# A change to a kernel

A Trainium2 kernel in raw Bass. Each change is traced through the code before it is run; then its result is given, and at the end why.

## The inputs

From the reference program:

~~~python
kernel_name = 'mk_seq_postln_d1_jaxref_r8_fe7d10'
~~~

The reference program's inputs, by name, type and shape:

~~~text
L0_attn_x: float32 [2, 1024, 128]
L0_attn_W_in: float32 [128, 512]
L0_attn_conv_w: float32 [256, 1, 4]
L0_attn_conv_b: float32 [256]
L0_attn_W_x: float32 [256, 32]
L0_attn_W_dt: float32 [256, 256]
L0_attn_b_dt: float32 [256]
L0_attn_A_log: float32 [16]
L0_attn_D: float32 [256]
L0_attn_W_out: float32 [256, 128]
L0_ffn_w_g: float32 [128, 8]
L0_ffn_c_fc: float32 [8, 128, 512]
L0_ffn_c_proj: float32 [8, 512, 128]
~~~

## The kernel

This version passes the check below. Parts that the changes do not touch are left out, as marked.

~~~python
from contextlib import ExitStack
import numpy as np
import concourse.bass as bass
from concourse import mybir
from concourse.alu_op_type import AluOpType as ALU
F32 = mybir.dt.float32
BF16 = mybir.dt.bfloat16
U32 = mybir.dt.uint32
ACT = mybir.ActivationFunctionType
AX = mybir.AxisListType
P = 128
BATCH, SEQ, D_MODEL = 2, 1024, 128
D_INNER, D_STATE, D_CONV = 256, 16, 4
TOKENS = BATCH * SEQ
DT = D_INNER // P
CH = 512
NCH = SEQ // CH
NQ = TOKENS // CH
TILES = TOKENS // P
TPC = CH // P
PAD = D_CONV - 1
N_EXP, TOP_K, D_HID = 8, 2, 512
HT = D_HID // P
NEG_INF = -1000000000.0
CAPACITY = int(TOP_K * 1.25 * TOKENS / N_EXP)
CAPACITY += CAPACITY % 2
SLOT_TILES = CAPACITY // P
assert SLOT_TILES * P == CAPACITY
SLOTS = N_EXP * CAPACITY
ROW = D_MODEL + 2
ROW_TO, ROW_WEIGHT = D_MODEL, D_MODEL + 1
RESULTS = TOP_K * TOKENS
NOWHERE = 4 * RESULTS
CLEARS = 8
PAIRS = N_EXP // 2
HALF = CAPACITY // 2
RUNS = TOP_K * TILES
EPS = 1e-05
UNITS = NCH * DT
class Tally:
    def __init__(self):
        self.n = 0
    def up(self, k=1):
        self.n += k
        return self.n
def layer_program(nc, x, W_in, channel_values, W_x, W_dt, A_log, W_out, w_g, c_fc, c_proj, out):
    with ExitStack() as ctx:
        def sb(name, shape, dt=F32):
            return ctx.enter_context(nc.sbuf_tensor(name, shape, dt))
        def sem(name):
            return ctx.enter_context(nc.semaphore(name))
        slot_rows = nc.dram_tensor("slot_rows", [SLOTS, ROW], F32, kind="Internal").ap()
        result_rows = nc.dram_tensor("result_rows", [RESULTS, D_MODEL], F32, kind="Internal").ap()
# ... lines 54 to 91 left out
        x1 = sent[:, 0, :, 0:D_MODEL]
        final = x_tok
        stats = sb("stats", [P, TILES, 6])
        moments = sb("moments", [P, TILES, 2])
        log_var = sb("log_var", [P, TILES])
        rstd = sb("rstd", [P, TILES])
        newton = sb("newton", [P, TILES])
        expert_number = sb("expert_number", [P, N_EXP])
        logits = sb("logits", [P, TILES, N_EXP])
        mean_logits = sb("mean_logits", [P, TILES // BATCH, N_EXP])
        sorted_logits = sb("sorted_logits", [P, TILES, N_EXP])
        sorted_experts = sb("sorted_experts", [P, TILES, N_EXP], U32)
        expert = sb("expert", [P, TOP_K, TILES])
        chosen = sb("chosen", [P, BATCH, TOP_K, TILES // BATCH, N_EXP], BF16)
        peak = sb("peak", [P, TILES])
        above = sb("above", [P, TOP_K + 1, TILES])
        exps = sb("exps", [P, TOP_K + 1, TILES])
        denom = sb("denom", [P, TILES])
        weight = sb("weight", [P, TOP_K, TILES])
# ... lines 111 to 125 left out
        result_weight = sb("result_weight", [P, 2, SLOT_TILES])
        x1_chan = x_chan
        hidden = [t[:, :, :].rearrange("p a b -> p (a b)")[:, 0:HT * CAPACITY].rearrange("p (h s) -> p h s", h=HT)
                  for t in (u, dt)]
        rows_chan = product[:, :, :, :].rearrange("p a b c -> p a (b c)")[:, :, 0:CAPACITY]
        rows_out = state[:, :, :, :].rearrange("p a b (j d) -> p a (b j) d", d=D_MODEL)[:, :, 0:SLOT_TILES, :]
        results = dtu[:, :, :].rearrange("p k (j d) -> p (k j) d", d=D_MODEL)
        psum = ctx.enter_context(nc.psum_tensor("psum", [P, 8, CH], F32))
        Y_BANK, A_BANK, B_BANK, C_BANK = 0, 4, 6, 7
        BC_BANK = [B_BANK, C_BANK, B_BANK, Y_BANK + 3]
        DT_BANK = [A_BANK, A_BANK, A_BANK, Y_BANK + 1]
# ... lines 137 to 165 left out
        dve_step = sem("dve_step")
# ... lines 167 to 173 left out
        scanned = sem("scanned")
        product_ready = sem("product_ready")
        summed = sem("summed")
        y_first_ready = sem("y_first_ready")
        gated = sem("gated")
        out_projected = sem("out_projected")
        residual_ready = sem("residual_ready")
        moments_ready = sem("moments_ready")
        rstd_ready = sem("rstd_ready")
        rstd_refined = sem("rstd_refined")
        first_x1_ready = sem("first_x1_ready")
        second_x1_ready = sem("second_x1_ready")
        w_g_summed = sem("w_g_summed")
        w_g_sum_copied = sem("w_g_sum_copied")
        x1_turned = sem("x1_turned")
        x1_chan_ready = sem("x1_chan_ready")
        logits_ready = sem("logits_ready")
        above_ready = sem("above_ready")
        exps_ready = sem("exps_ready")
        chosen_ready = sem("chosen_ready")
        ranks_counted = sem("ranks_counted")
# ... lines 195 to 207 left out
        proj_done = sem("proj_done")
        rows_out_ready = sem("rows_out_ready")
# ... lines 210 to 212 left out
        results_loaded = [sem(f"results_loaded{g}") for g in range(NQ)]
        sent_copied = sem("sent_copied")
        sent_tagged = sem("sent_tagged")
        moments2_ready = sem("moments2_ready")
        rstd2_ready = sem("rstd2_ready")
        out_ready = sem("out_ready")
        out_stored = sem("out_stored")
        block = ctx.enter_context(nc.Block())
        x_rows = x.rearrange("b (j p) d -> p (b j) d", p=P)
        out_rows = out.rearrange("b (j p) d -> p (b j) d", p=P)
        LAST = BATCH * D_STATE - 1
        GROUPS = TILES // TPC
        HALF_TILES = TILES // BATCH
        COUNTS = TOP_K * HALF_TILES * N_EXP
        @block.sync
        def _(sp):
            for q in range(NQ):
                sp.dma_start(x_tok[:, TPC * q:TPC * (q + 1), :], x_rows[:, TPC * q:TPC * (q + 1), :]).then_inc(x_loaded[q], 16)
                if q == 0:
                    sp.dma_start(w_in_sb[:, :], W_in).then_inc(w_in_loaded, 16)
            sp.dma_start(w_out_sb[:, :, :], W_out.rearrange("(t p) m -> p t m", p=P)).then_inc(w_late_loaded, 16)
            sp.dma_start(w_g_sb[:, :], w_g).then_inc(w_late_loaded, 16)
            sp.wait_ge(blanks_made, 2)
            blank_slots = slot_rows.rearrange("(g p r) d -> g p (r d)", g=CLEARS, p=P)
            blank_results = result_rows.rearrange("(g p r) d -> g p (r d)", g=CLEARS, p=P)
            for g in range(CLEARS):
                sp.dma_start(blank_slots[g], blank[:, :, :].rearrange("p r d -> p (r d)")).then_inc(rows_cleared, 16)
                sp.dma_start(blank_results[g], zeros[:, :]).then_inc(rows_cleared, 16)
            def load_first(g, i):
                sp.dma_start(fc_sb[:, i, :], c_fc[bass.ds(2 * g + i, 1), :, :].rearrange("e p m -> p (e m)")).then_inc(fc_loaded[i], 16)
            def load_second(g, i):
                sp.dma_start(proj_sb[:, i, :, :],
                             c_proj[bass.ds(2 * g + i, 1), :, :].rearrange("e (h p) m -> p (e h) m", p=P)).then_inc(proj_loaded[i], 16)
            def load_rows(g, i):
                sp.dma_start(rows_in[:, i, :, :],
                             slot_rows[bass.ds((2 * g + i) * CAPACITY, CAPACITY), :].rearrange("(s p) d -> p s d", p=P)).then_inc(rows_loaded[i], 16)
            for i in range(2):
                load_first(0, i)
                load_second(0, i)
            sp.wait_ge(scattered, 16 * RUNS)
            for i in range(2):
                load_rows(0, i)
            with sp.Fori(1, PAIRS) as g:
                for i in range(2):
                    e = 2 * g + i
                    sp.wait_ge(rows_turned, e - 1)
                    sp.wait_ge(tags_copied, e - 1)
                    load_rows(g, i)
                    sp.wait_ge(fc_done, HT * (e - 1))
                    load_first(g, i)
                    sp.wait_ge(proj_done, e - 1)
                    load_second(g, i)
            for i in range(2):
                sp.wait_ge(results_sent[i], 16 * SLOT_TILES * PAIRS)
            in_order = result_rows.rearrange("(k j p) d -> p (k j) d", k=TOP_K, p=P)
            for g in range(GROUPS):
                for k in range(TOP_K):
                    at = slice(k * TILES + TPC * g, k * TILES + TPC * (g + 1))
                    sp.dma_start(results[:, at, :], in_order[:, at, :]).then_inc(results_loaded[g], 16)
            for g in range(GROUPS):
                sp.wait_ge(out_ready, TPC * (g + 1))
                sp.dma_start(out_rows[:, TPC * g:TPC * (g + 1), :], final[:, TPC * g:TPC * (g + 1), :]).then_inc(out_stored, 16)
            sp.wait_ge(out_stored, 16 * GROUPS)
        @block.tensor
        def _(pe):
# ... lines 278 to 294 left out
            def project_bc(q):
                for k in range(DT):
                    last = nc.tensor.matmul(psum[:, BC_BANK[q], :], w_x4[:, k, :, :].rearrange("p a b -> p (a b)"),
                                            u[:, k, q * CH:(q + 1) * CH], start=(k == 0), stop=(k == DT - 1))
                last.then_inc(bc_projected, 1)
            def project_dt(q, r):
                for k in range(DT):
                    last = nc.tensor.matmul(psum[:, DT_BANK[q] + r, :], w_dt_sb[:, k, r * P:(r + 1) * P],
                                            u[:, k, q * CH:(q + 1) * CH], start=(k == 0), stop=(k == DT - 1))
                last.then_inc(dt_projected, 1)
# ... lines 305 to 346 left out
            def add_to_y(i, c):
                for d in range(DT):
                    pe.wait_ge(product_ready, UNITS * i + DT * c + d + 1)
                    nc.tensor.matmul(psum[:, Y_BANK + DT * c + d, :], ident[:, :], product[:, c, d, :],
                                     start=False, stop=True, skip_group_check=True).then_inc(summed, 1)
            def start_y(b, c, channels=range(DT)):
                for d in channels:
                    t = b * SEQ + c * CH
                    nc.tensor.matmul(psum[:, Y_BANK + DT * c + d, :], diag_d[:, d, :], u[:, d, t:t + CH],
                                     start=True, stop=True, skip_group_check=True)
# ... lines 357 to 403 left out
            OUT_BANKS = [B_BANK, C_BANK, Y_BANK, Y_BANK + 1]
# ... lines 405 to 455 left out
            def turn_rows(g, i):
                e = 2 * g + i
                pe.wait_ge(rows_loaded[i], 16 * (g + 1))
                if not (isinstance(e, int) and e == 0):
                    pe.wait_ge(rows_chan_ready, e)
                for s in range(SLOT_TILES):
                    last = nc.tensor.transpose(psum[:, s // TPC, (s % TPC) * P:(s % TPC + 1) * P], rows_in[:, i, s, 0:D_MODEL], ident[:, :])
                last.then_inc(rows_turned, 1)
            def first_layer(g, i):
                e = 2 * g + i
                first = isinstance(e, int) and e == 0
                pe.wait_ge(fc_loaded[i], 16 * (g + 1))
                pe.wait_ge(rows_chan_ready, e + 1)
                for h in range(HT):
                    if not (first and h < 2):
                        pe.wait_ge(hidden_ready, HT * e + h - 1)
                    for s in range(2):
                        last = nc.tensor.matmul(psum[:, 2 + 2 * (h % 2) + s, 0:HALF], fc_sb[:, i, h * P:(h + 1) * P],
                                                rows_chan[:, i, s * HALF:(s + 1) * HALF], start=True, stop=True)
                    last.then_inc(fc_done, 1)
            def second_layer(g, i):
                e = 2 * g + i
                pe.wait_ge(proj_loaded[i], 16 * (g + 1))
                pe.wait_ge(hidden_ready, HT * (e + 1))
                if not (isinstance(e, int) and e == 0):
                    pe.wait_ge(rows_out_ready, e)
                for s in range(SLOT_TILES):
                    for h in range(HT):
                        last = nc.tensor.matmul(psum[:, 6 + s // TPC, (s % TPC) * P:(s % TPC + 1) * P], hidden[i][:, h, s * P:(s + 1) * P],
                                                proj_sb[:, i, h, :], start=(h == 0), stop=(h == HT - 1))
                last.then_inc(proj_done, 1)
            pe.wait_ge(ranks_taken, 2)
            turn_rows(0, 0)
            first_layer(0, 0)
            turn_rows(0, 1)
            def expert_pair(g):
                first_layer(g, 1)
                turn_rows(g + 1, 0)
                second_layer(g, 0)
                first_layer(g + 1, 0)
# ... lines 496 to 504 left out
        def _(act):
# ... lines 506 to 515 left out
            def add_dt_bias(q):
                for d in range(DT):
                    act.wait_ge(dt_projected, DT * q + d + 1)
                    nc.scalar.activation(dt[:, d, q * CH:(q + 1) * CH], psum[:, DT_BANK[q] + d, :], ACT.Identity,
                                         bias=b_dt_sb[:, d:d + 1]).then_inc(dt_raw_ready, 1)
            act.preload_act_table(ACT.Silu)
            act.wait_ge(pick_made, 1)
# ... lines 523 to 592 left out
            def decays(i, b, chunks=range(NCH)):
                n = i - D_STATE * b
                first = isinstance(i, int) and i == 0
                for c in chunks:
                    if first:
                        act.wait_ge(dt_ready, DT * (c + 1))
                    for d in range(DT):
# ... lines 600 to 602 left out
                        nc.scalar.activation(psum[:, A_BANK + d, :], dt[:, d, t:t + CH], ACT.Exp,
                                             scale=a_neg[:, DT * c + d, bass.ds(n, 1)]).then_inc(decay_ready, 1)
                    act.wait_ge(c_spread, NCH * i + c + 1)
                    if not first:
                        act.wait_ge(product_ready, UNITS * (i - 1) + DT * (c + 1))
# ... lines 608 to 616 left out
            with act.Fori(4, D_STATE) as i:
                decays(i, 0)
            act.wait_ge(dt_ready, DT * NQ)
            decays(D_STATE, 1)
            for c in range(NCH):
                for d in range(DT):
                    act.wait_ge(summed, UNITS * (D_STATE - 1) + DT * c + d + 1)
                    nc.scalar.activation(y_first[:, c, d, :], psum[:, Y_BANK + DT * c + d, :], ACT.Copy).then_inc(y_first_ready, 1)
                decays(D_STATE + 1, 1, [c])
            with act.Fori(D_STATE + 2, 2 * D_STATE) as i:
                decays(i, 1)
            def inverse_root(tiles, ready, value, done):
                act.wait_ge(ready, value)
                nc.scalar.activation(log_var[:, tiles], moments[:, tiles, 1], ACT.Ln, scale=-2.0).then_inc(act_step, 1)
                act.wait_ge(act_step, step.up())
                nc.scalar.activation(rstd[:, tiles], log_var[:, tiles], ACT.Exp, scale=-0.5).then_inc(done, 1)
            for b in range(BATCH):
                half = slice(HALF_TILES * b, HALF_TILES * (b + 1))
                for g in range(NCH * b, NCH * (b + 1)):
                    act.wait_ge(x1_turned, g + 1)
                    nc.scalar.activation(x1_chan[:, g * CH:(g + 1) * CH], psum[:, A_BANK + g % 2, :], ACT.Copy).then_inc(x1_chan_ready, 1)
                inverse_root(half, moments_ready, b + 1, rstd_ready)
                for g in range(NCH * b, NCH * (b + 1)):
                    act.wait_ge(second_x1_ready if b else first_x1_ready, TPC * (g - NCH * b + 1))
                    tiles = slice(TPC * g, TPC * (g + 1))
                    nc.scalar.activation(sent[:, 1, tiles, 0:D_MODEL], sent[:, 0, tiles, 0:D_MODEL], ACT.Copy).then_inc(sent_copied, 1)
                act.wait_ge(above_ready, 2 * (b + 1))
                nc.scalar.activation(exps[:, :, half], above[:, :, half], ACT.Exp).then_inc(exps_ready, 1)
            act.preload_act_table(ACT.Gelu)
            def activate_hidden(g, i):
                e = 2 * g + i
                first = isinstance(g, int) and g == 0
                if not first:
                    act.wait_ge(proj_done, e - 1)
                for h in range(HT):
                    act.wait_ge(fc_done, HT * e + h + 1)
                    nc.scalar.activation(hidden[i][:, h, :].rearrange("p (s k) -> p s k", s=2),
                                         psum[:, 2 + 2 * (h % 2):4 + 2 * (h % 2), 0:HALF], ACT.Gelu).then_inc(hidden_ready, 1)
            for i in range(2):
                activate_hidden(0, i)
            with act.Fori(1, PAIRS) as g:
                for i in range(2):
                    activate_hidden(g, i)
            act.preload_act_table_set("natural_log_exp_and_others")
            for g in range(GROUPS):
                inverse_root(slice(TPC * g, TPC * (g + 1)), moments2_ready, g + 1, rstd2_ready)
        @block.gpsimd
        def _(gp):
            step = Tally()
            nc.gpsimd.memset(ident[:, :], 0.0).then_inc(ident_made, 1)
            gp.wait_ge(ident_made, 1)
            nc.gpsimd.affine_select(out=ident[:, :], in_=ident[:, :], compare_op=ALU.not_equal, fill=1.0, base=0,
                                    pattern=[[-1, P]], channel_multiplier=1).then_inc(ident_made, 1)
            nc.gpsimd.memset(pick[:, :], 0.0).then_inc(gp_step, 1)
            for base in (0, 64, 96):
                gp.wait_ge(gp_step, step.up())
                nc.gpsimd.affine_select(out=pick[:, :], in_=pick[:, :], compare_op=ALU.not_equal, fill=1.0, base=-base,
                                        pattern=[[-1, 2 * D_STATE]], channel_multiplier=1).then_inc(pick_made if base == 96 else gp_step, 1)
            nc.gpsimd.memset(upto[:, :], 1.0).then_inc(gp_step, 1)
            gp.wait_ge(gp_step, step.up())
            nc.gpsimd.affine_select(out=upto[:, :], in_=upto[:, :], compare_op=ALU.is_ge, fill=0.0, base=0,
                                    pattern=[[1, P]], channel_multiplier=-1).then_inc(gp_step, 1)
            nc.gpsimd.memset(ones[:, :], 1.0).then_inc(gp_step, 1)
            nc.gpsimd.memset(ones_wide[:, :], 1.0).then_inc(gp_step, 1)
            nc.gpsimd.iota(expert_number[:, :], pattern=[[1, N_EXP]], base=0, channel_multiplier=0,
                           allow_small_or_imprecise_dtypes=True).then_inc(gp_step, 1)
            nc.gpsimd.memset(run_totals[:, :, :, :], 0.0).then_inc(gp_step, 1)
            nc.gpsimd.memset(run_keep[:, :, :, :], 1.0).then_inc(gp_step, 1)
            gp.wait_ge(gp_step, step.up(6))
            nc.gpsimd.memset(run_keep[:, :, :, 0:1], 0.0).then_inc(consts_made, 1)
            nc.gpsimd.memset(blank[:, :, :], 0.0).then_inc(gp_step, 1)
            gp.wait_ge(gp_step, step.up())
            nc.gpsimd.memset(blank[:, :, ROW_TO:ROW_TO + 1], float(NOWHERE)).then_inc(blanks_made, 1)
            nc.gpsimd.memset(zeros[:, :], 0.0).then_inc(blanks_made, 1)
            nc.gpsimd.iota(sent[:, :, :, ROW_TO], pattern=[[TOKENS, TOP_K], [P, TILES]], base=0, channel_multiplier=1,
                           allow_small_or_imprecise_dtypes=True).then_inc(sent_tagged, 1)
            gp.wait_ge(vectors_loaded, 16 * 2)
            for d in range(DT):
                nc.gpsimd.tensor_tensor(diag_d[:, d, :], ident[:, :], d_sb[:, d:d + 1].to_broadcast([P, P]), ALU.mult).then_inc(diag_ready, 1)
            def times_u(q):
                for d in range(DT):
                    gp.wait_ge(dt_ready, DT * q + d + 1)
                    at = slice(q * CH, (q + 1) * CH)
                    nc.gpsimd.tensor_tensor(dtu[:, d, at], dt[:, d, at], u[:, d, at], ALU.mult).then_inc(dtu_ready, 1)
            for q in range(NCH):
                times_u(q)
            def products(i):
                first = isinstance(i, int) and i == 0
                for c in range(NCH):
                    gp.wait_ge(c_ready, NCH * i + c + 1)
                    gp.wait_ge(scanned, UNITS * i + DT * (c + 1))
                    if not first:
                        gp.wait_ge(summed, UNITS * (i - 1) + DT * (c + 1))
                    nc.gpsimd.tensor_tensor(product[:, c, :, :], state[:, c, :, :],
                                            c_wide[:, c, :].unsqueeze(1).to_broadcast([P, DT, CH]), ALU.mult).then_inc(product_ready, DT)
            products(0)
            products(1)
            times_u(NCH)
            with gp.Fori(2, BATCH * D_STATE) as i:
                products(i)
            gp.wait_ge(rows_cleared, 16 * 2 * CLEARS)
            gp.wait_ge(sent_tagged, 1)
            def scatter(k, j):
                gp.indirect_dma_start(out=slot_rows, out_offset=bass.IndirectOffsetOnAxis(ap=scatter_at[:, k, j:j + 1], axis=0),
                                      in_=sent[:, k, j, :], in_offset=None, bounds_check=SLOTS - 1,
                                      oob_is_err=False).then_inc(scattered, 16)
            gp.wait_ge(rstd_refined, 1)
            for j in range(HALF_TILES):
                if j % TPC == 0:
                    gp.wait_ge(x1_turned, j // TPC + 1)
                nc.gpsimd.tensor_scalar(x1[:, j, :], x1[:, j, :], moments[:, j, 0:1], rstd[:, j:j + 1],
                                        ALU.subtract, ALU.mult).then_inc(first_x1_ready, 1)
            gp.wait_ge(slots_ready, 2)
            gp.wait_ge(first_x1_ready, HALF_TILES)
            gp.wait_ge(sent_copied, NCH)
            for j in range(HALF_TILES):
                scatter(1, j)
            gp.wait_ge(scattered, 16 * HALF_TILES)
            for j in range(HALF_TILES):
                scatter(0, j)
            gp.wait_ge(slots_ready, 4)
            gp.wait_ge(second_x1_ready, HALF_TILES)
            gp.wait_ge(sent_copied, GROUPS)
            for k in range(TOP_K):
                for j in range(HALF_TILES, TILES):
                    scatter(k, j)
            for g in range(PAIRS):
                for i in range(2):
                    gp.wait_ge(rows_out_ready, 2 * g + i + 1)
                    for s in range(SLOT_TILES):
                        gp.indirect_dma_start(out=result_rows, out_offset=bass.IndirectOffsetOnAxis(ap=result_at[:, i, s:s + 1], axis=0),
                                              in_=rows_out[:, i, s, :], in_offset=None, bounds_check=RESULTS - 1,
                                              oob_is_err=False).then_inc(results_sent[i], 16)
        @block.vector
        def _(dve):
            step = Tally()
            for b in range(BATCH):
                nc.vector.memset(x_in[:, :, b, 0:PAD], 0.0).then_inc(pads_made, 1)
            def copy_x(q):
                dve.wait_ge(x_turned, q + 1)
                nc.vector.tensor_copy(x_chan[:, q * CH:(q + 1) * CH], psum[:, C_BANK, :]).then_inc(x_chan_ready, 1)
            def convolve(q):
                b, c = divmod(q, NCH)
                for d in range(DT):
                    dve.wait_ge(x_in_ready, DT * q + d + 1)
                    nc.vector.tensor_scalar(u[:, d, q * CH:(q + 1) * CH], x_in[:, d, b, c * CH:(c + 1) * CH],
                                            conv_w_sb[:, d, 0:1], conv_b_sb[:, d:d + 1], ALU.mult, ALU.add).then_inc(dve_step, 1)
                for k in range(1, D_CONV):
                    first = step.up(DT) - DT
                    for d in range(DT):
                        dve.wait_ge(dve_step, first + d + 1)
                        part = u[:, d, q * CH:(q + 1) * CH]
                        nc.vector.scalar_tensor_tensor(part, x_in[:, d, b, c * CH + k:(c + 1) * CH + k], conv_w_sb[:, d, k:k + 1], part,
                                                       ALU.mult, ALU.add).then_inc(conv_done if k == PAD else dve_step, 1)
            def take_scan_inputs(q):
                at = slice(q * CH, (q + 1) * CH)
                dve.wait_ge(bc_projected, q + 1)
                nc.vector.tensor_copy(bc_parts[:, at], psum[:, BC_BANK[q], :]).then_inc(dve_step, 1)
                high_done = step.up()
                dve.wait_ge(dve_step, high_done)
                nc.vector.tensor_tensor(bc_rest[64:, :], psum[64:, BC_BANK[q], :], bc_parts[64:, at], ALU.subtract).then_inc(dve_step, 1)
                rest_done = step.up()
                dve.wait_ge(dve_step, rest_done)
                nc.vector.tensor_copy(bc_parts[64:, at], bc_rest[64:, :]).then_inc(dve_step, 1)
                dve.wait_ge(dve_step, step.up())
                nc.vector.tensor_tensor(bc_parts[96:, at], bc_rest[96:, :], bc_parts[96:, at], ALU.subtract).then_inc(bc_taken, 1)
            copy_x(0)
            dve.wait_ge(vectors_loaded, 16 * 2)
# ... lines 785 to 796 left out
            def finish_dt(q, d):
                dve.wait_ge(soft_ready, DT * q + d + 1)
                part = dt[:, d, q * CH:(q + 1) * CH]
                nc.vector.scalar_tensor_tensor(part, part, 0.0, soft[:, q % 2, d, :], ALU.max, ALU.add).then_inc(dt_ready, 1)
# ... lines 801 to 831 left out
            def gate(b, c):
                t = b * SEQ + c * CH
                for d in range(DT):
# ... lines 835 to 840 left out
                    part = z_gate[:, d, t:t + CH]
                    nc.vector.tensor_tensor(part, part, y, ALU.mult).then_inc(gated, 1)
            for d in range(DT):
                finish_dt(1, d)
# ... lines 845 to 848 left out
            at = slice((NQ - 1) * CH, NQ * CH)
            dve.wait_ge(dt_ready, DT * NQ)
            nc.vector.tensor_tensor(dtu[:, :, at], dt[:, :, at], u[:, :, at], ALU.mult).then_inc(last_dtu_ready, 1)
            with dve.Fori(4, D_STATE - 1) as i:
                scans(i, 0, 0)
            dve.wait_ge(dtu_ready, DT * (NQ - 1))
            dve.wait_ge(last_dtu_ready, 1)
            scans(D_STATE - 1, 0, 1)
# ... lines 857 to 860 left out
            scans(LAST, 1, None)
            def take_moments(rows, g):
                tiles = slice(TPC * g, TPC * (g + 1))
                for j in range(TPC * g, TPC * (g + 1)):
                    nc.vector.bn_stats(stats[:, j, :], rows[:, j, :]).then_inc(dve_step, 1)
                first = step.up(TPC) - TPC
                for j in range(TPC):
                    dve.wait_ge(dve_step, first + j + 1)
                    nc.vector.bn_aggr(moments[:, TPC * g + j, :], stats[:, TPC * g + j, :]).then_inc(dve_step, 1)
                dve.wait_ge(dve_step, step.up(TPC))
                return nc.vector.tensor_scalar(moments[:, tiles, 1], moments[:, tiles, 1], EPS, -0.5, ALU.add, ALU.mult)
            def refine(tiles, ready, value, done=None):
                dve.wait_ge(ready, value)
                nc.vector.tensor_tensor(newton[:, tiles], rstd[:, tiles], rstd[:, tiles], ALU.mult).then_inc(dve_step, 1)
                dve.wait_ge(dve_step, step.up())
                nc.vector.tensor_tensor(newton[:, tiles], newton[:, tiles], moments[:, tiles, 1], ALU.mult).then_inc(dve_step, 1)
                dve.wait_ge(dve_step, step.up())
                nc.vector.scalar_tensor_tensor(rstd[:, tiles], newton[:, tiles], 1.5, rstd[:, tiles], ALU.add, ALU.mult).then_inc(done or dve_step, 1)
                if done is None:
                    dve.wait_ge(dve_step, step.up())
                else:
                    dve.wait_ge(done, value)
            def normalize(rows, g, done):
                for j in range(TPC * g, TPC * (g + 1)):
                    nc.vector.tensor_scalar(rows[:, j, :], rows[:, j, :], moments[:, j, 0:1], rstd[:, j:j + 1],
                                            ALU.subtract, ALU.mult).then_inc(done, 1)
            def take_residual(g):
                tiles = slice(TPC * g, TPC * (g + 1))
                bank = [B_BANK, C_BANK, Y_BANK, Y_BANK + 1][g]
                dve.wait_ge(out_projected, g + 1)
                nc.vector.tensor_tensor(x1[:, tiles, :], x_tok[:, tiles, :],
                                        psum[:, bank, :].rearrange("p (j d) -> p j d", d=D_MODEL), ALU.add).then_inc(residual_ready, 1)
            def first_norm_moments(g):
                dve.wait_ge(residual_ready, g + 1)
                take_moments(x1, g).then_inc(moments_ready if g % NCH else dve_step, 1)
                if g % NCH == 0:
                    dve.wait_ge(dve_step, step.up())
            def first_refine(b):
                refine(slice(HALF_TILES * b, HALF_TILES * (b + 1)), rstd_ready, b + 1, rstd_refined)
            def chain(ins):
                ins.then_inc(dve_step, 1)
                dve.wait_ge(dve_step, step.up())
            shape = [P, TOP_K, HALF_TILES, N_EXP]
            def choose(b):
                half = slice(HALF_TILES * b, HALF_TILES * (b + 1))
                if b == 0:
                    dve.wait_ge(w_g_summed, 1)
                    nc.vector.tensor_copy(w_g_sum[:, :], psum[:, C_BANK, 0:N_EXP]).then_inc(w_g_sum_copied, 1)
                    dve.wait_ge(w_g_sum_copied, 1)
                chain(nc.vector.tensor_tensor(mean_logits[:, :, :], moments[:, half, 0].unsqueeze(2).to_broadcast(shape[:1] + shape[2:]),
                                              w_g_sum[:, :].unsqueeze(1).to_broadcast(shape[:1] + shape[2:]), ALU.mult))
                dve.wait_ge(logits_ready, b + 1)
                nc.vector.tensor_tensor(logits[:, half, :],
                                        psum[:, B_BANK, HALF_TILES * N_EXP * b:HALF_TILES * N_EXP * (b + 1)].rearrange(
                                            "p (j e) -> p j e", e=N_EXP), mean_logits[:, :, :], ALU.subtract).then_inc(logits_copied, 1)
                dve.wait_ge(logits_copied, b + 1)
                chain(nc.vector.tensor_tensor(logits[:, half, :], logits[:, half, :],
                                              rstd[:, half].unsqueeze(2).to_broadcast(shape[:1] + shape[2:]), ALU.mult))
                for j in range(HALF_TILES * b, HALF_TILES * (b + 1)):
                    nc.vector.max(sorted_logits[:, j, :], logits[:, j, :]).then_inc(dve_step, 1)
                first = step.up(HALF_TILES) - HALF_TILES
                for j in range(HALF_TILES):
                    at = HALF_TILES * b + j
                    dve.wait_ge(dve_step, first + j + 1)
                    nc.vector.max_index(sorted_experts[:, at, :], sorted_logits[:, at, :], logits[:, at, :]).then_inc(dve_step, 1)
                dve.wait_ge(dve_step, step.up(HALF_TILES))
                top = sorted_logits[:, half, 0:TOP_K].rearrange("p j k -> p k j")
                chain(nc.vector.tensor_copy(expert[:, :, half], sorted_experts[:, half, 0:TOP_K].rearrange("p j k -> p k j")))
                dve.wait_ge(consts_made, 1)
                nc.vector.tensor_tensor(chosen[:, b, :, :, :], expert[:, :, half].unsqueeze(3).to_broadcast(shape),
                                        expert_number[:, :].unsqueeze(1).unsqueeze(1).to_broadcast(shape), ALU.is_equal).then_inc(chosen_ready, 1)
                chain(nc.vector.tensor_scalar(peak[:, half], top[:, 0, :], NEG_INF, None, ALU.max))
                nc.vector.tensor_scalar(above[:, TOP_K, half], peak[:, half], -1.0, NEG_INF, ALU.mult, ALU.add).then_inc(above_ready, 1)
                nc.vector.tensor_tensor(above[:, 0:TOP_K, half], top, peak[:, half].unsqueeze(1).to_broadcast([P, TOP_K, HALF_TILES]),
                                        ALU.subtract).then_inc(above_ready, 1)
                for k, offset in enumerate((-1, CAPACITY)):
                    nc.vector.tensor_scalar(slot_base[:, k, half], expert[:, k, half], float(CAPACITY), float(4 * SLOTS + offset),
                                            ALU.mult, ALU.add).then_inc(dve_step, 1)
                    step.up()
                dve.wait_ge(exps_ready, b + 1)
                chain(nc.vector.tensor_tensor(denom[:, half], exps[:, 0, half], exps[:, 1, half], ALU.add))
                chain(nc.vector.scalar_tensor_tensor(denom[:, half], exps[:, TOP_K, half], float(N_EXP - TOP_K), denom[:, half], ALU.mult, ALU.add))
                chain(nc.vector.reciprocal(denom[:, half], denom[:, half]))
                chain(nc.vector.tensor_tensor(weight[:, :, half], exps[:, 0:TOP_K, half],
                                              denom[:, half].unsqueeze(1).to_broadcast([P, TOP_K, HALF_TILES]), ALU.mult))
            def place(b):
                half = slice(HALF_TILES * b, HALF_TILES * (b + 1))
                dve.wait_ge(ranks_counted, b + 1)
                at = slice(b * COUNTS, (b + 1) * COUNTS)
                chain(nc.vector.tensor_copy(run_totals[:, :, :, HALF_TILES * b + 1:HALF_TILES * (b + 1) + 1],
                                            psum[:, C_BANK, (BATCH + b) * COUNTS:(BATCH + b + 1) * COUNTS].rearrange(
                                                "p (k j e) -> p e k j", k=TOP_K, e=N_EXP)))
                flat = lambda a: a[:, :, :, :].rearrange("p a b c -> p (a b c)")
                chain(nc.vector.tensor_tensor_scan(flat(run_before), flat(run_keep), flat(run_totals), 0.0, ALU.mult, ALU.add))
                nc.vector.tensor_tensor(ranks[:, :, :, :], run_before[:, :, :, half].rearrange("p e k j -> p k j e"),
                                        psum[:, C_BANK, at].rearrange("p (k j e) -> p k j e", k=TOP_K, e=N_EXP), ALU.add).then_inc(ranks_taken, 1)
                dve.wait_ge(ranks_taken, b + 1)
                if b:
                    nc.vector.tensor_tensor(firsts[:, :, :], chosen[:, b, 1, :, :],
                                            run_before[:, :, 0, TILES].unsqueeze(1).to_broadcast(shape[:1] + shape[2:]), ALU.mult).then_inc(dve_step, 1)
                    step.up()
                chain(nc.vector.tensor_tensor(ranks[:, :, :, :], ranks[:, :, :, :], chosen[:, b, :, :, :], ALU.mult))
                if b:
                    nc.vector.tensor_reduce(first_count[:, :], firsts[:, :, :], axis=AX.X, op=ALU.add).then_inc(dve_step, 1)
                    step.up()
                chain(nc.vector.tensor_reduce(rank[:, :, half], ranks[:, :, :, :], axis=AX.X, op=ALU.add))
                if b:
                    nc.vector.tensor_tensor(first_count[:, :], first_count[:, :], rank[:, 1, half], ALU.add).then_inc(dve_step, 1)
                    step.up()
                nc.vector.tensor_tensor(slot_base[:, 0, half], slot_base[:, 0, half], rank[:, 0, half], ALU.add).then_inc(dve_step, 1)
                step.up()
                chain(nc.vector.tensor_tensor(slot_base[:, 1, half], slot_base[:, 1, half], rank[:, 1, half], ALU.subtract))
                if b:
                    nc.vector.tensor_scalar(kept[:, 0, half], rank[:, 0, half], float(CAPACITY), None, ALU.is_le).then_inc(dve_step, 1)
                    step.up()
                    chain(nc.vector.tensor_scalar(kept[:, 1, half], first_count[:, :], float(CAPACITY), None, ALU.is_le))
                else:
                    chain(nc.vector.tensor_scalar(kept[:, :, half], rank[:, :, half], float(CAPACITY), None, ALU.is_le))
                nc.vector.tensor_tensor(sent[:, :, half, ROW_WEIGHT], weight[:, :, half], kept[:, :, half], ALU.mult).then_inc(slots_ready, 1)
                nc.vector.scalar_tensor_tensor(scatter_at[:, :, half], kept[:, :, half], -float(4 * SLOTS), slot_base[:, :, half],
                                               ALU.mult, ALU.add).then_inc(slots_ready, 1)
            take_residual(0)
            first_norm_moments(0)
# ... lines 984 to 986 left out
            first_refine(0)
            choose(0)
            place(0)
            gate(1, 1)
            take_residual(2)
            take_residual(3)
            first_norm_moments(2)
            first_norm_moments(3)
            first_refine(1)
            for g in range(NCH, NQ):
                dve.wait_ge(x1_turned, g + 1)
                normalize(x1, g, second_x1_ready)
            choose(1)
            place(1)
            def copy_turned(g, i):
                e = 2 * g + i
                dve.wait_ge(rows_turned, e + 1)
                nc.vector.tensor_scalar(tags[:, bass.ds(e, 1), :, :].rearrange("p a s k -> p (a s) k"),
                                        rows_in[:, i, :, ROW_TO:ROW], 1.0, None, ALU.mult).then_inc(tags_copied, 1)
                if not (isinstance(g, int) and g == 0):
                    dve.wait_ge(fc_done, HT * (e - 1))
                nc.vector.tensor_copy(rows_chan[:, i, :], psum[:, 0:2, :].rearrange("p b c -> p (b c)")[:, 0:CAPACITY]).then_inc(rows_chan_ready, 1)
            def copy_results(g, i):
                e = 2 * g + i
                if not (isinstance(g, int) and g == 0):
                    dve.wait_ge(results_sent[i], 16 * SLOT_TILES * g)
                dve.wait_ge(tags_copied, e + 1)
                tag = tags[:, bass.ds(e, 1), :, :].rearrange("p a s k -> p (a s) k")
                nc.vector.tensor_scalar(result_at[:, i, :], tag[:, :, 0], 1.0, None, ALU.mult).then_inc(result_tagged, 1)
                nc.vector.tensor_scalar(result_weight[:, i, :], tag[:, :, 1], 1.0, None, ALU.mult).then_inc(result_tagged, 1)
                dve.wait_ge(result_tagged, 2 * (e + 1))
                dve.wait_ge(proj_done, e + 1)
                nc.vector.tensor_tensor(rows_out[:, i, :, :],
                                        psum[:, 6:8, :].rearrange("p b (j d) -> p (b j) d", d=D_MODEL)[:, 0:SLOT_TILES, :],
                                        result_weight[:, i, :].unsqueeze(2).to_broadcast([P, SLOT_TILES, D_MODEL]),
                                        ALU.mult).then_inc(rows_out_ready, 1)
            for i in range(2):
                copy_turned(0, i)
            for i in range(2):
                copy_turned(1, i)
                copy_results(0, i)
            with dve.Fori(2, PAIRS) as g:
                for i in range(2):
                    copy_turned(g, i)
                    copy_results(g - 1, i)
            for i in range(2):
                copy_results(PAIRS - 1, i)
            for g in range(GROUPS):
                tiles = slice(TPC * g, TPC * (g + 1))
                dve.wait_ge(results_loaded[g], 16 * TOP_K)
                dve.wait_ge(first_x1_ready if g < NCH else second_x1_ready, TPC * (g % NCH + 1))
                chain(nc.vector.tensor_tensor(final[:, tiles, :], x1[:, tiles, :], results[:, tiles, :], ALU.add))
                chain(nc.vector.tensor_tensor(final[:, tiles, :], final[:, tiles, :],
                                              results[:, TILES + TPC * g:TILES + TPC * (g + 1), :], ALU.add))
                take_moments(final, g).then_inc(moments2_ready, 1)
                if g:
                    refine(slice(TPC * (g - 1), TPC * g), rstd2_ready, g)
                    normalize(final, g - 1, out_ready)
            refine(slice(TPC * (GROUPS - 1), TILES), rstd2_ready, GROUPS)
            normalize(final, GROUPS - 1, out_ready)
def kernel(L0_attn_x, L0_attn_W_in, L0_attn_conv_w, L0_attn_conv_b, L0_attn_W_x, L0_attn_W_dt, L0_attn_b_dt,
           L0_attn_A_log, L0_attn_D, L0_attn_W_out, L0_ffn_w_g, L0_ffn_c_fc, L0_ffn_c_proj):
    import concourse.bacc as bacc
    from concourse.bass_utils import run_bass_kernel_spmd
    columns = [np.asarray(a).reshape(D_INNER, -1) for a in (L0_attn_conv_w, L0_attn_conv_b, L0_attn_b_dt, L0_attn_D)]
    channel_values = np.concatenate(columns, axis=1).reshape(DT, P, D_CONV + 3).transpose(1, 0, 2)
    inputs = {"x": L0_attn_x, "W_in": L0_attn_W_in, "channel_values": channel_values, "W_x": L0_attn_W_x, "W_dt": L0_attn_W_dt,
              "A_log": L0_attn_A_log, "W_out": L0_attn_W_out, "w_g": L0_ffn_w_g, "c_fc": L0_ffn_c_fc, "c_proj": L0_ffn_c_proj}
    arrays = {f"in_{name}": np.ascontiguousarray(a) for name, a in inputs.items()}
    nc = bacc.Bacc("TRN2", target_bir_lowering=False, num_devices=1)
    args = [nc.dram_tensor(name, a.shape, mybir.dt.from_np(a.dtype), kind="ExternalInput").ap() for name, a in arrays.items()]
    args.append(nc.dram_tensor("out", (BATCH, SEQ, D_MODEL), F32, kind="ExternalOutput").ap())
    layer_program(nc, *args)
    result = run_bass_kernel_spmd(nc, [arrays], core_ids=[0])
    return result.results[0]["out"]
~~~

## The check

Each version is built for the chip and then run in the instruction-level simulator with its race detector on. The run must end, and the outputs must be finite and agree with the reference within bounds. A version can fail by a data race, a semaphore race, a deadlock, NaN or inf, wrong values, a read of memory that it has not written, or a refusal by the build. The simulator fills memory that was never written with NaN and refuses most reads of bytes that still belong to an earlier tile.

## Change 1, to the kernel above

~~~diff
--- before.py
+++ after.py
@@ -98,6 +98,7 @@
         newton = sb("newton", [P, TILES])
         expert_number = sb("expert_number", [P, N_EXP])
         logits = sb("logits", [P, TILES, N_EXP])
+        shift = sb("shift", [P, TILES])
         mean_logits = sb("mean_logits", [P, TILES // BATCH, N_EXP])
         sorted_logits = sb("sorted_logits", [P, TILES, N_EXP])
         sorted_experts = sb("sorted_experts", [P, TILES, N_EXP], U32)
@@ -180,9 +181,12 @@
         residual_ready = sem("residual_ready")
         moments_ready = sem("moments_ready")
         rstd_ready = sem("rstd_ready")
-        rstd_refined = sem("rstd_refined")
-        first_x1_ready = sem("first_x1_ready")
-        second_x1_ready = sem("second_x1_ready")
+        shift_ready = sem("shift_ready")
+        x1_ready = sem("x1_ready")
+        last_proj_done = sem("last_proj_done")
+        last_rows_out_ready = sem("last_rows_out_ready")
+        first_added = sem("first_added")
+        shift2_ready = sem("shift2_ready")
         w_g_summed = sem("w_g_summed")
         w_g_sum_copied = sem("w_g_sum_copied")
         x1_turned = sem("x1_turned")
@@ -221,6 +225,7 @@
         x_rows = x.rearrange("b (j p) d -> p (b j) d", p=P)
         out_rows = out.rearrange("b (j p) d -> p (b j) d", p=P)
         LAST = BATCH * D_STATE - 1
+        LAST_BANK = [0, 1, 6, 7, 2]
         GROUPS = TILES // TPC
         HALF_TILES = TILES // BATCH
         COUNTS = TOP_K * HALF_TILES * N_EXP
@@ -480,10 +485,14 @@
                 if not (isinstance(e, int) and e == 0):
                     pe.wait_ge(rows_out_ready, e)
                 for s in range(SLOT_TILES):
+                    bank, at = (LAST_BANK[s], 0) if isinstance(e, int) and e == N_EXP - 1 else (6 + s // TPC, s % TPC)
                     for h in range(HT):
-                        last = nc.tensor.matmul(psum[:, 6 + s // TPC, (s % TPC) * P:(s % TPC + 1) * P], hidden[i][:, h, s * P:(s + 1) * P],
+                        last = nc.tensor.matmul(psum[:, bank, at * P:(at + 1) * P], hidden[i][:, h, s * P:(s + 1) * P],
                                                 proj_sb[:, i, h, :], start=(h == 0), stop=(h == HT - 1))
-                last.then_inc(proj_done, 1)
+                    if isinstance(e, int) and e == N_EXP - 1:
+                        last.then_inc(last_proj_done, 1)
+                if not (isinstance(e, int) and e == N_EXP - 1):
+                    last.then_inc(proj_done, 1)
             pe.wait_ge(ranks_taken, 2)
             turn_rows(0, 0)
             first_layer(0, 0)
@@ -630,18 +639,25 @@
                 nc.scalar.activation(log_var[:, tiles], moments[:, tiles, 1], ACT.Ln, scale=-2.0).then_inc(act_step, 1)
                 act.wait_ge(act_step, step.up())
                 nc.scalar.activation(rstd[:, tiles], log_var[:, tiles], ACT.Exp, scale=-0.5).then_inc(done, 1)
+            def normalize(rows, g, done):
+                for j in range(TPC * g, TPC * (g + 1)):
+                    nc.scalar.activation(rows[:, j, :], rows[:, j, :], ACT.Identity, scale=rstd[:, j:j + 1],
+                                         bias=shift[:, j:j + 1]).then_inc(done, 1)
             for b in range(BATCH):
                 half = slice(HALF_TILES * b, HALF_TILES * (b + 1))
                 for g in range(NCH * b, NCH * (b + 1)):
                     act.wait_ge(x1_turned, g + 1)
                     nc.scalar.activation(x1_chan[:, g * CH:(g + 1) * CH], psum[:, A_BANK + g % 2, :], ACT.Copy).then_inc(x1_chan_ready, 1)
                 inverse_root(half, moments_ready, b + 1, rstd_ready)
+                act.wait_ge(shift_ready, b + 1)
                 for g in range(NCH * b, NCH * (b + 1)):
-                    act.wait_ge(second_x1_ready if b else first_x1_ready, TPC * (g - NCH * b + 1))
+                    normalize(x1, g, x1_ready)
+                act.wait_ge(above_ready, 2 * (b + 1))
+                nc.scalar.activation(exps[:, :, half], above[:, :, half], ACT.Exp).then_inc(exps_ready, 1)
+                for g in range(NCH * b, NCH * (b + 1)):
+                    act.wait_ge(x1_ready, TPC * (g + 1))
                     tiles = slice(TPC * g, TPC * (g + 1))
                     nc.scalar.activation(sent[:, 1, tiles, 0:D_MODEL], sent[:, 0, tiles, 0:D_MODEL], ACT.Copy).then_inc(sent_copied, 1)
-                act.wait_ge(above_ready, 2 * (b + 1))
-                nc.scalar.activation(exps[:, :, half], above[:, :, half], ACT.Exp).then_inc(exps_ready, 1)
             act.preload_act_table(ACT.Gelu)
             def activate_hidden(g, i):
                 e = 2 * g + i
@@ -660,6 +676,11 @@
             act.preload_act_table_set("natural_log_exp_and_others")
             for g in range(GROUPS):
                 inverse_root(slice(TPC * g, TPC * (g + 1)), moments2_ready, g + 1, rstd2_ready)
+                if g:
+                    act.wait_ge(shift2_ready, g)
+                    normalize(final, g - 1, out_ready)
+            act.wait_ge(shift2_ready, GROUPS)
+            normalize(final, GROUPS - 1, out_ready)
         @block.gpsimd
         def _(gp):
             step = Tally()
@@ -720,14 +741,8 @@
                 gp.indirect_dma_start(out=slot_rows, out_offset=bass.IndirectOffsetOnAxis(ap=scatter_at[:, k, j:j + 1], axis=0),
                                       in_=sent[:, k, j, :], in_offset=None, bounds_check=SLOTS - 1,
                                       oob_is_err=False).then_inc(scattered, 16)
-            gp.wait_ge(rstd_refined, 1)
-            for j in range(HALF_TILES):
-                if j % TPC == 0:
-                    gp.wait_ge(x1_turned, j // TPC + 1)
-                nc.gpsimd.tensor_scalar(x1[:, j, :], x1[:, j, :], moments[:, j, 0:1], rstd[:, j:j + 1],
-                                        ALU.subtract, ALU.mult).then_inc(first_x1_ready, 1)
             gp.wait_ge(slots_ready, 2)
-            gp.wait_ge(first_x1_ready, HALF_TILES)
+            gp.wait_ge(x1_ready, HALF_TILES)
             gp.wait_ge(sent_copied, NCH)
             for j in range(HALF_TILES):
                 scatter(1, j)
@@ -735,18 +750,27 @@
             for j in range(HALF_TILES):
                 scatter(0, j)
             gp.wait_ge(slots_ready, 4)
-            gp.wait_ge(second_x1_ready, HALF_TILES)
+            gp.wait_ge(x1_ready, TILES)
             gp.wait_ge(sent_copied, GROUPS)
             for k in range(TOP_K):
                 for j in range(HALF_TILES, TILES):
                     scatter(k, j)
             for g in range(PAIRS):
                 for i in range(2):
-                    gp.wait_ge(rows_out_ready, 2 * g + i + 1)
+                    last = 2 * g + i == N_EXP - 1
+                    if not last:
+                        gp.wait_ge(rows_out_ready, 2 * g + i + 1)
                     for s in range(SLOT_TILES):
+                        if last:
+                            gp.wait_ge(last_rows_out_ready, s + 1)
                         gp.indirect_dma_start(out=result_rows, out_offset=bass.IndirectOffsetOnAxis(ap=result_at[:, i, s:s + 1], axis=0),
                                               in_=rows_out[:, i, s, :], in_offset=None, bounds_check=RESULTS - 1,
                                               oob_is_err=False).then_inc(results_sent[i], 16)
+            gp.wait_ge(x1_ready, TILES)
+            for g in range(GROUPS):
+                tiles = slice(TPC * g, TPC * (g + 1))
+                gp.wait_ge(results_loaded[g], 16 * TOP_K)
+                nc.gpsimd.tensor_tensor(final[:, tiles, :], x1[:, tiles, :], results[:, tiles, :], ALU.add).then_inc(first_added, 1)
         @block.vector
         def _(dve):
             step = Tally()
@@ -869,21 +893,15 @@
                     nc.vector.bn_aggr(moments[:, TPC * g + j, :], stats[:, TPC * g + j, :]).then_inc(dve_step, 1)
                 dve.wait_ge(dve_step, step.up(TPC))
                 return nc.vector.tensor_scalar(moments[:, tiles, 1], moments[:, tiles, 1], EPS, -0.5, ALU.add, ALU.mult)
-            def refine(tiles, ready, value, done=None):
+            def refine(tiles, ready, value, done):
                 dve.wait_ge(ready, value)
                 nc.vector.tensor_tensor(newton[:, tiles], rstd[:, tiles], rstd[:, tiles], ALU.mult).then_inc(dve_step, 1)
                 dve.wait_ge(dve_step, step.up())
                 nc.vector.tensor_tensor(newton[:, tiles], newton[:, tiles], moments[:, tiles, 1], ALU.mult).then_inc(dve_step, 1)
                 dve.wait_ge(dve_step, step.up())
-                nc.vector.scalar_tensor_tensor(rstd[:, tiles], newton[:, tiles], 1.5, rstd[:, tiles], ALU.add, ALU.mult).then_inc(done or dve_step, 1)
-                if done is None:
-                    dve.wait_ge(dve_step, step.up())
-                else:
-                    dve.wait_ge(done, value)
-            def normalize(rows, g, done):
-                for j in range(TPC * g, TPC * (g + 1)):
-                    nc.vector.tensor_scalar(rows[:, j, :], rows[:, j, :], moments[:, j, 0:1], rstd[:, j:j + 1],
-                                            ALU.subtract, ALU.mult).then_inc(done, 1)
+                nc.vector.scalar_tensor_tensor(rstd[:, tiles], newton[:, tiles], 1.5, rstd[:, tiles], ALU.add, ALU.mult).then_inc(dve_step, 1)
+                dve.wait_ge(dve_step, step.up())
+                nc.vector.scalar_tensor_tensor(shift[:, tiles], moments[:, tiles, 0], -1.0, rstd[:, tiles], ALU.mult, ALU.mult).then_inc(done, 1)
             def take_residual(g):
                 tiles = slice(TPC * g, TPC * (g + 1))
                 bank = [B_BANK, C_BANK, Y_BANK, Y_BANK + 1][g]
@@ -896,7 +914,7 @@
                 if g % NCH == 0:
                     dve.wait_ge(dve_step, step.up())
             def first_refine(b):
-                refine(slice(HALF_TILES * b, HALF_TILES * (b + 1)), rstd_ready, b + 1, rstd_refined)
+                refine(slice(HALF_TILES * b, HALF_TILES * (b + 1)), rstd_ready, b + 1, shift_ready)
             def chain(ins):
                 ins.then_inc(dve_step, 1)
                 dve.wait_ge(dve_step, step.up())
@@ -993,9 +1011,6 @@
             first_norm_moments(2)
             first_norm_moments(3)
             first_refine(1)
-            for g in range(NCH, NQ):
-                dve.wait_ge(x1_turned, g + 1)
-                normalize(x1, g, second_x1_ready)
             choose(1)
             place(1)
             def copy_turned(g, i):
@@ -1015,6 +1030,12 @@
                 nc.vector.tensor_scalar(result_at[:, i, :], tag[:, :, 0], 1.0, None, ALU.mult).then_inc(result_tagged, 1)
                 nc.vector.tensor_scalar(result_weight[:, i, :], tag[:, :, 1], 1.0, None, ALU.mult).then_inc(result_tagged, 1)
                 dve.wait_ge(result_tagged, 2 * (e + 1))
+                if isinstance(e, int) and e == N_EXP - 1:
+                    for s in range(SLOT_TILES):
+                        dve.wait_ge(last_proj_done, s + 1)
+                        nc.vector.tensor_scalar(rows_out[:, i, s, :], psum[:, LAST_BANK[s], 0:P],
+                                                result_weight[:, i, s:s + 1], None, ALU.mult).then_inc(last_rows_out_ready, 1)
+                    return
                 dve.wait_ge(proj_done, e + 1)
                 nc.vector.tensor_tensor(rows_out[:, i, :, :],
                                         psum[:, 6:8, :].rearrange("p b (j d) -> p (b j) d", d=D_MODEL)[:, 0:SLOT_TILES, :],
@@ -1034,16 +1055,13 @@
             for g in range(GROUPS):
                 tiles = slice(TPC * g, TPC * (g + 1))
                 dve.wait_ge(results_loaded[g], 16 * TOP_K)
-                dve.wait_ge(first_x1_ready if g < NCH else second_x1_ready, TPC * (g % NCH + 1))
-                chain(nc.vector.tensor_tensor(final[:, tiles, :], x1[:, tiles, :], results[:, tiles, :], ALU.add))
+                dve.wait_ge(first_added, g + 1)
                 chain(nc.vector.tensor_tensor(final[:, tiles, :], final[:, tiles, :],
                                               results[:, TILES + TPC * g:TILES + TPC * (g + 1), :], ALU.add))
                 take_moments(final, g).then_inc(moments2_ready, 1)
                 if g:
-                    refine(slice(TPC * (g - 1), TPC * g), rstd2_ready, g)
-                    normalize(final, g - 1, out_ready)
-            refine(slice(TPC * (GROUPS - 1), TILES), rstd2_ready, GROUPS)
-            normalize(final, GROUPS - 1, out_ready)
+                    refine(slice(TPC * (g - 1), TPC * g), rstd2_ready, g, shift2_ready)
+            refine(slice(TPC * (GROUPS - 1), TILES), rstd2_ready, GROUPS, shift2_ready)
 def kernel(L0_attn_x, L0_attn_W_in, L0_attn_conv_w, L0_attn_conv_b, L0_attn_W_x, L0_attn_W_dt, L0_attn_b_dt,
            L0_attn_A_log, L0_attn_D, L0_attn_W_out, L0_ffn_w_g, L0_ffn_c_fc, L0_ffn_c_proj):
     import concourse.bacc as bacc
~~~

### Trace

**Step 1. The diff in order.**
- New SBUF tile `shift` [128,16] F32, 64 bytes per partition.
- Semaphores: `rstd_refined`, `first_x1_ready`, `second_x1_ready` removed; `shift_ready`, `x1_ready`, `last_proj_done`, `last_rows_out_ready`, `first_added`, `shift2_ready` added.
- `LAST_BANK = [0, 1, 6, 7, 2]`.
- PE `second_layer`: expert 7 writes five banks at column 0 and increments `last_proj_done` per slot tile; other experts keep `proj_done`.
- ACT: new `normalize` (Identity, scale `rstd`, bias `shift`) for `x1`; `exps` now comes before the `sent` copies; `final` is normalized on ACT in the tail.
- GpSimd: `x1` normalization removed, waits renamed, expert 7 scatters per tile, and `x1 + results` moves here, into `final`.
- DVE: `refine` writes `shift`; `normalize` is removed; `copy_results` has a branch for expert 7; the tail waits on `first_added`.

**Step 2. Is `shift` legal and correct?** `scalar_tensor_tensor(shift, moments[...,0], -1.0, rstd, mult, mult)` gives -mean·rstd. ACT computes func(scale·in + bias), hence rstd·x − mean·rstd, equal to the removed subtract-then-multiply up to rounding. The Trainium skill, on ScalarE's activation LUTs, allows scale and bias both as `[128,1]` pointers and lists identity among the functions with a 1 ULP budget. All operands here are in SBUF. Values hold.

**Step 3. `refine` counts.** Three increments of `dve_step` (two on `newton`, one on `rstd`), three `step.up()` with waits. The `shift` write follows the wait for `rstd`, so `shift_ready` = b+1 means `rstd` is refined as well. DVE does not wait for `shift`, and no DVE line reads it. `choose` reads `rstd`, whose write was waited on.

**Step 4. Removed waits around `x1`.** Could ACT overwrite raw `x1` before PE has transposed it? For b=0 ACT waits `x1_turned` 1 and 2 in its copy loop before `normalize`; for b=1 it waits 3 and 4. Could `bn_stats` still be reading? For b=0, groups 0 and 1 end with waits in `take_moments`, and `moments_ready` comes before `rstd_ready` and `shift_ready`. For b=1 the same chain reaches `shift_ready` 2. Both old readers are covered.

**Step 5. `x1_ready` values.** Only ACT increments it: 8 for b=0, 16 after b=1. The `sent` copies wait `TPC*(g+1)`: 4, 8, 12, 16, so the same-engine read after write has a semaphore. GpSimd waits 8 before the first scatters, with `sent_copied` 2 and `slots_ready` 2; then 16, 4 and 4. The DVE's `ROW_WEIGHT` column is not among the bytes ACT writes (0:128 of each row).

**Step 6. Is there a cycle ACT–DVE?** For b=0, ACT writes `rstd_ready` 1 and waits `shift_ready` 1. DVE runs `first_refine(0)` before `choose(0)`, so it supplies this without needing `exps`. ACT then waits `above_ready` 2, set before DVE waits `exps_ready` 1. `logits_ready` needs `x1_chan`, which ACT copied earlier. The b=1 trip repeats this with 2, 2, 4 and 2. The bodies of `turn_x1` and `make_logits` are left out and are not guessed at. No cycle appears in the printed lines.

**Step 7. DVE without its `x1_turned` waits.** After `first_refine(1)` comes `choose(1)`. It writes `mean_logits` (SBUF, DVE only), then waits `logits_ready` 2 before reading PSUM bank 6. The removed waits guarded only the in-place `x1` write, which has gone.

**Step 8. Expert 7 on PE.** The loop tail is partly unprinted, but `expert_pair(g)` touches expert g+1, so the last `second_layer(3,1)` can only stand outside such a loop, with e=7 an integer.
Bank by bank:
- 0 and 1 held the turned rows of expert 7; `first_layer(3,1)` waits `rows_chan_ready` 8 before its matmuls, and DVE has read them by then.
- 6 and 7 held expert 6; PE waits `rows_out_ready` 7.
- 2 was read by ACT for h=0 and h=2; PE waits `hidden_ready` 32.

Every tile has its own bank, so `start=True` clears no other open group. The output is 128 fp32 columns within one bank.

**Step 9. Does DVE collide with PE while it drains?** DVE waits `last_proj_done` s+1 and reads `LAST_BANK[s]`; PE is then at `LAST_BANK[s+1]` or later. At s=0 DVE reads bank 0, PE writes 1; at s=2 bank 6 against 7; at s=4 bank 2, PE finished. The PSUM page of the Trainium skill makes bank × quadrant the collision unit, so the five distinct banks avoid it. Matmuls finish in program order, so the count names the right tile.

**Step 10. Old counters now stop at 7.** `proj_done`: sync waits at most e−1 = 6, ACT at most 6, DVE up to 7 for expert 6. `rows_out_ready`: PE's largest wait is 7, GpSimd's is 7. Nobody in print waits for 8. For expert 7 DVE first waits `results_sent[1]` ≥ 240 (three rounds of five scatters) before it rewrites `rows_out[:,1]` and `result_at[:,1]`. It waits `result_tagged` 16 before multiplying, so `last_rows_out_ready` s+1 also covers `result_at` for GpSimd. Scatters total 4·5·16 = 320 per i, which sync expects.

**Step 11. Tail, GpSimd.** `final` is `x_tok`. Its old DVE readers in `take_residual` precede `shift_ready`, hence `x1_ready` 16, for which GpSimd waits. `results_loaded[g]` 32 covers both loads. All operands are SBUF F32, so there is no PSUM access. DVE waits `first_added` g+1 before its in-place add and also `results_loaded[g]` for the second half.

**Step 12. Tail, ACT and DVE.** g=0: DVE gives `moments2_ready` 1; ACT gives `rstd2_ready` 1. g=1: DVE gives 2, refines tiles 0–3 into `shift2_ready` 1; ACT does root 1, waits 1, normalizes group 0. g=3: DVE gives 4, refines group 2 (value 3); ACT does root 3, waits 3, normalizes group 2. Last: `refine` waits `rstd2_ready` 4 and gives `shift2_ready` 4; ACT normalizes group 3. `out_ready` climbs 4, 8, 12, 16 as sync waits. Do phase-two writes of `rstd` and `shift` overtake phase-one reads? ACT's reads end in `x1_ready`, then scatters, loads and `results_loaded`, all earlier than `moments2_ready`; DVE's own reads, `choose`'s of `rstd` among them, come before its increments of `moments2_ready`.

**Step 13. Resources.** 64 bytes more, and three semaphores net. The total cannot be formed from the printed lines.

**Step 14. Weighing.** No fault was found. The riskiest new access is expert 7's use of banks 0, 1 and 2 for output; `pe.wait_ge(hidden_ready, HT * (e + 1))` closes bank 2, and `rows_chan_ready` e+1 closes banks 0 and 1. What remains is unseen lines. The forecast is that the version passes.

Verdict before the run: it passes the check (chance of passing: 88 in 100).

### Result

The version passed the check.

## Why change 1 passed

A near version failed with a data race:

~~~text
PsumBankConflict: PSUM bank conflict (core 0): DVE READ(psum) and the earlier PE WRITE(psum) both use PSUM bank 6, partitions 0-31, and nothing orders them: the earlier instruction is PE instruction #657 and engine DVE is only synchronized with PE instructions through #647.
Prior Instruction I-849 :  PE Matmult out=[dt.float32@psum_set+3456:[[4096, 128], [1, 128]]] in=[dt.float32@proj_sb_set+640:[[1024, 128], [1, 128]], dt.float32@dt_set+1024:[[4096, 128], [1, 128]]] start_tensor_calc=False stop_tensor_calc=False tile_size=(128, 128) tile_position=(0, 0) 
[cut]
~~~

From that version to this one:

~~~diff
--- before.py
+++ after.py
@@ -226,4 +226,5 @@
         out_rows = out.rearrange("b (j p) d -> p (b j) d", p=P)
         LAST = BATCH * D_STATE - 1
+        LAST_BANK = [0, 1, 6, 7, 2]
         GROUPS = TILES // TPC
         HALF_TILES = TILES // BATCH
@@ -485,6 +486,7 @@
                     pe.wait_ge(rows_out_ready, e)
                 for s in range(SLOT_TILES):
+                    bank, at = (LAST_BANK[s], 0) if isinstance(e, int) and e == N_EXP - 1 else (6 + s // TPC, s % TPC)
                     for h in range(HT):
-                        last = nc.tensor.matmul(psum[:, 6 + s // TPC, (s % TPC) * P:(s % TPC + 1) * P], hidden[i][:, h, s * P:(s + 1) * P],
+                        last = nc.tensor.matmul(psum[:, bank, at * P:(at + 1) * P], hidden[i][:, h, s * P:(s + 1) * P],
                                                 proj_sb[:, i, h, :], start=(h == 0), stop=(h == HT - 1))
                     if isinstance(e, int) and e == N_EXP - 1:
@@ -1032,5 +1034,5 @@
                     for s in range(SLOT_TILES):
                         dve.wait_ge(last_proj_done, s + 1)
-                        nc.vector.tensor_scalar(rows_out[:, i, s, :], psum[:, 6 + s // TPC, (s % TPC) * P:(s % TPC + 1) * P],
+                        nc.vector.tensor_scalar(rows_out[:, i, s, :], psum[:, LAST_BANK[s], 0:P],
                                                 result_weight[:, i, s:s + 1], None, ALU.mult).then_inc(last_rows_out_ready, 1)
                     return
~~~

The risky place is the per-tile drain of expert 7. DVE passes `dve.wait_ge(last_proj_done, s + 1)` and reads tile s while PE still computes later tiles.

The near version kept `6 + s // TPC`, so tiles 0 to 3 share bank 6. In the message, offset 3456 = 6·512 + 384 is tile 3 in bank 6. Its operands, `proj_sb` +640 = 512 + 128 and `dt` +1024 = 640 + 384, make it the h=1 matmul. With four matmuls a tile and the count through #647, #657 is the tenth later; if #647 closes tile 0, that is again tile 3, h=1. The DVE read is then likely that of tile 0, which the message does not print.

The deciding rule, from the PSUM skill page and the message, is that two engines may not use one bank × quadrant unordered, whatever the columns. `LAST_BANK = [0, 1, 6, 7, 2]` gives each tile its own bank, so no later PE write meets DVE's read. The borrowed banks are free: `rows_chan_ready` reaches 8 before `first_layer(3, 1)`, `pe.wait_ge(hidden_ready, HT * (e + 1))` is 32 for bank 2, and `rows_out_ready` 7 frees banks 6 and 7. On a chip the near version would risk `PSUM_COLLISION` and wrong data (not run).

The trace in hindsight. The forecast was right. Step 9 decided it: five distinct banks, with DVE at least one tile behind PE; step 8 showed those banks free. Step 8 has one false phrase: "`expert_pair(g)` touches expert g+1". The code calls `turn_rows(g + 1, 0)` and `first_layer(g + 1, 0)`, which is pair g+1, expert 2g+2. The other counts hold on recount: 240, 320, 16 and 32. That `second_layer(3, 1)` is reached with an integer e is an inference over left-out lines, and step 6 left `turn_x1` and `make_logits` unseen. The pass settles both doubts for the simulator, along with the space that step 13 could not total.

To carry over. When a single wait on a whole PSUM result is split into waits per tile, check that no tile still being written shares a bank and quadrant with the tile being read, and that each bank borrowed for this has had its last reader waited for.
